# A change to a kernel

A Trainium2 kernel in raw Bass. Each change is traced through the code before it is run; then its result is given, and at the end why.

## The inputs

From the reference program:

~~~python
kernel_name = 'mk_flamingo_gated_d1_seqx_r8_5dbd93'
~~~

The reference program's inputs, by name, type and shape:

~~~text
x: float32 [8, 128, 256]
ctx_2048: float32 [8, 128, 256]
g_xattn: float32 [1]
g_ffn: float32 [1]
L0_xattn_ssm_kernel: float32 [16, 256]
L0_xattn_D: float32 [16]
L0_ffn_w_norm: float32 [256]
L0_ffn_w_router: float32 [256, 32]
L0_ffn_w_gate: float32 [32, 256, 176]
L0_ffn_w_up: float32 [32, 256, 176]
L0_ffn_w_down: float32 [32, 176, 256]
L0_ffn_sw_gate: float32 [256, 704]
L0_ffn_sw_up: float32 [256, 704]
L0_ffn_sw_down: float32 [704, 256]
L0_ffn_w_shared_gate: float32 [256, 1]
~~~

## The kernel

This version passes the check below. Parts that the changes do not touch are left out, as marked.

~~~python
import concourse.bass as bass
from concourse import mybir
from contextlib import ExitStack
F32, F32R, BF16, I32, U32 = mybir.dt.float32, mybir.dt.float32r, mybir.dt.bfloat16, mybir.dt.int32, mybir.dt.uint32
ALU, ACT, AX = mybir.AluOpType, mybir.ActivationFunctionType, mybir.AxisListType
def build(nc, x, ctx, g_xattn, g_ffn, ker, skip, w_norm, w_router, w_gate, w_up, w_down, sw_gate, sw_up,
          sw_down, w_sgate, out, filt_dram, slots_dram, yexp_dram):
    B, P, L = x.shape
    NHEAD = ker.shape[0]
    HD = P // NHEAD
    E, D, F = w_gate.shape
    FS = sw_gate.shape[1]
    TOPK, CAP = 4, 128
    EPS_LN, EPS_RMS = 1e-5, 1e-6
    GB = 2
    G = B // GB
    NB = L // P
    GC = NHEAD * GB * HD
    QH = 4
    UNITS = NB * NHEAD // QH
    HALF = F // 2
    NS = FS // F
    NR = E + 1
# ... lines 24 to 30 stand in the diff
        sb = lambda name, shape, dt=F32: es.enter_context(nc.sbuf_tensor(name, shape, dt))
        sem = lambda name: es.enter_context(nc.semaphore(name))
        bank = [es.enter_context(nc.psum_tensor(f"bank{i}", [P, 512], F32)) for i in range(8)]
        ident = sb("ident", [P, P])
        before = sb("before", [P, P], BF16)
        ones = sb("ones", [P, P], BF16)
        expert_no = sb("expert_no", [P, E])
        filt_pad = sb("filt_pad", [NHEAD, P + L])
        skip_sb = sb("skip_sb", [NHEAD, 1])
        gates = sb("gates", [P, 2])
# ... lines 41 to 43 left out
        wnc = sb("wnc", [P, 2])
        wr = sb("wr", [P, 2, NR])
        wsg = sb("wsg", [P, 2])
        x_sb = sb("x_sb", [P, B, L])
        ctx_sb = sb("ctx_sb", [P, B, L])
        ctx_rev = sb("ctx_rev", [P, 2, GB, NB, P])
        q_sb = sb("q_sb", [P, 2, GB, L])
        stats = sb("stats", [P, B, 6])
        mv = sb("mv", [P, B, 2])
        ve = sb("ve", [P, B])
        sd = sb("sd", [P, B])
        rq = sb("rq", [P, B])
        nbq = sb("nbq", [P, B])
        cT = sb("cT", [P, 2, NB, GC])
        qT = sb("qT", [P, G, NB, GC])
# ... lines 59 to 61 left out
        oT = sb("oT", [P, 2, NB, GC])
        stats2 = sb("stats2", [P, GB, 6])
        mv2 = sb("mv2", [P, GB, 2])
        rv_in = sb("rv_in", [P, 2, GB])
        rv_sd = sb("rv_sd", [P, 2, GB])
# ... lines 67 to 73 stand in the diff
        onehot = sb("onehot", [P, GB, TOPK, E])
        chosen = sb("chosen", [P, B, E], BF16)
        pick = sb("pick", [P, GB, TOPK, E])
        posc, dropf = (sb(n, [P, GB, TOPK]) for n in ("posc", "dropf"))
        pos, kept, rowf, wtmp = (sb(n, [P, B, TOPK]) for n in ("pos", "kept", "rowf", "wtmp"))
        sumr, rsum, den, rden = (sb(n, [P, B]) for n in ("sumr", "rsum", "den", "rden"))
        row_put = sb("row_put", [P, B * TOPK], I32)
        row_get = sb("row_get", [P, B * TOPK], I32)
        w_tok = sb("w_tok", [P, B, TOPK])
        w_sh = sb("w_sh", [P, B])
        sgu = [sb(n, [P, 2, 2, FS], F32R) for n in ("sgu_hi", "sgu_lo")]
        sdn = [sb(n, [HALF, NS, 2, D], F32R) for n in ("sdn_hi", "sdn_lo")]
# ... lines 86 to 88 left out
        wdn = sb("wdn", [HALF, 2 * RW, 2, D])
# ... lines 90 to 93 left out
        sdn_raw = wdn[:].rearrange("p r c d -> p (r c d)")[:, 0:NS * 2 * D].rearrange("p (s c d) -> p s c d", s=NS, c=2)
        toep_flat = toep[:].rearrange("p h l -> p (h l)")
        xe = toep_flat[:, 0:2 * RX * D].rearrange("p (n d) -> p n d", d=D)
        ye = toep_flat[:, 2 * RX * D:4 * RX * D].rearrange("p (n d) -> p n d", d=D)
        xeT = toep_flat[:, 4 * RX * D:4 * RX * D + 4 * P].rearrange("p (u c t) -> p u c t", u=2, c=2)
        aT = toep_flat[0:HALF, 4 * RX * D + 4 * P:4 * RX * D + 8 * P].rearrange("p (u c t) -> p u c t", u=2, c=2)
        back = kv[:].rearrange("p g m h n -> p (g m h n)")[:, 0:B * TOPK * D].rearrange("p (t k d) -> p t k d", t=B, k=TOPK)
        def sems(names):
            return [sem(n) for n in names.split()]
        in_filt, in_gates, in_small, in_shared, filt_out, slots_zeroed, rows_put, out_done = sems(
            "in_filt in_gates in_small in_shared filt_out slots_zeroed rows_put out_done")
        in_ctx = [sem(f"in_ctx{g}") for g in range(G)]
        in_x = [sem(f"in_x{g}") for g in range(G)]
# ... lines 107 to 110 left out
        in_back = [sem(f"in_back{i}") for i in range(2)]
        pool_step, consts, filt_ready, tanh_ready, gate_ready, wr_ready, split_hi, split_lo = sems(
            "pool_step consts filt_ready tanh_ready gate_ready wr_ready split_hi split_lo")
# ... lines 114 to 119 left out
        xt_done, xt_ready, gu_done, silu_done, a_ready, at_done, at_ready, dn_done, y_ready = sems(
            "xt_done xt_ready gu_done silu_done a_ready at_done at_ready dn_done y_ready")
        xs_hi_ready, xs_ready, sgu_done, ssilu_done, sa_ready, sat_done, sat_hi, sat_ready, sdn_done, sy_read = sems(
            "xs_hi_ready xs_ready sgu_done ssilu_done sa_ready sat_done sat_hi sat_ready sdn_done sy_read")
        added, tile_ready = sems("added tile_ready")
        B_OUT = bank[2]
        B_XT = bank[7]
        B_LOG = B_RANK = bank[3]
# ... lines 128 to 130 left out
        def after(eng, semaphore, count, least):
            if not isinstance(count, int) or count >= least:
                eng.wait_ge(semaphore, count)
        block = es.enter_context(nc.Block())
        def w_load(eng, pair, slot):
            two = lambda w: w.rearrange("(n e) r f -> n e r f", e=2)[bass.ds(pair, 1)].rearrange(
# ... lines 137 to 140 left out
        pair_rows = lambda t, pair: t.rearrange("(n e c) d -> n c e d", e=2, c=CAP)[bass.ds(pair, 1)].rearrange(
            "n c e d -> c (n e) d")
        @block.sync
        def _(sp):
            grp = lambda t, g: t[GB * g:GB * (g + 1)].rearrange("b p n -> p b n")
            sp.dma_start(filt_pad[:, P:], ker).then_inc(in_filt, 16)
            sp.dma_start(ctx_sb[:, 0:GB], grp(ctx, 0)).then_inc(in_ctx[0], 16)
            sp.dma_start(x_sb[:, 0:GB], grp(x, 0)).then_inc(in_x[0], 16)
            sp.wait_ge(filt_ready, 1)
            sp.dma_start(filt_dram, filt_pad[:]).then_inc(filt_out, 16)
            sp.dma_start(ctx_sb[:, GB:2 * GB], grp(ctx, 1)).then_inc(in_ctx[1], 16)
            sp.dma_start(x_sb[:, GB:2 * GB], grp(x, 1)).then_inc(in_x[1], 16)
            sp.wait_ge(filt_out, 16)
            for n in range(NHEAD // QH):
                sp.dma_start(toep[:, n * QH:(n + 1) * QH], bass.AP(
                    tensor=filt_dram.tensor, offset=1 + n * QH * (P + L), ap=[[1, P], [P + L, QH], [1, L]])).then_inc(in_toep[n], 16)
                if n < G - 2:
                    sp.dma_start(ctx_sb[:, GB * (n + 2):GB * (n + 3)], grp(ctx, n + 2)).then_inc(in_ctx[n + 2], 16)
                    sp.dma_start(x_sb[:, GB * (n + 2):GB * (n + 3)], grp(x, n + 2)).then_inc(in_x[n + 2], 16)
            sp.dma_start(sgu_raw[:, 0].rearrange("p c f -> p (c f)"), sw_gate.rearrange("(p c) f -> p (c f)", c=2)).then_inc(in_shared, 16)
            sp.dma_start(sgu_raw[:, 1].rearrange("p c f -> p (c f)"), sw_up.rearrange("(p c) f -> p (c f)", c=2)).then_inc(in_shared, 16)
# ... lines 162 to 168 stand in the diff
            sp.wait_ge(rows_put, 16 * B * TOPK)
            def load_rows(pair, slot):
                sp.dma_start(xe[:, 2 * slot:2 * slot + 2], pair_rows(slots_dram, pair)).then_inc(in_xe[slot], 16)
            for pair in range(RX):
                load_rows(pair, pair)
            def pair_step(t, u, load_x=True, load_w=True, store=True):
                if load_x:
                    sp.wait_ge(xt_done, t * 2 + 2)
                    load_rows(t + 2, u % RX)
                if load_w:
                    sp.wait_ge(dn_done, t * 2)
                    w_load(sp, t + RW - 1, (u + RW - 1) % RW)
                if store:
                    n = (u + 1) % RX
                    sp.wait_ge(y_ready, t * 2)
                    sp.dma_start(pair_rows(yexp_dram, t - 1), ye[:, 2 * n:2 * n + 2]).then_inc(y_out[n], 16)
            NP = E // 2
            pair_step(0, 0, load_w=False, store=False)
            with sp.Fori(0, (NP - RW) // RW) as i:
                for u in range(RW):
# ... lines 189 to 199 stand in the diff
                half = cT[:, g % 2, m, hh * GC // 2:(hh + 1) * GC // 2].rearrange("p (n i) -> p n i", i=HD)
                n = GC // 2 // HD
                eng.tensor_tensor(
                    kv[:, g % 2, m, hh * NHEAD // 2:(hh + 1) * NHEAD // 2].rearrange("p h (b j i) -> p (h b) j i", b=GB, j=HD),
                    half.unsqueeze(3).broadcast_to((P, n, HD, HD)),
                    half.unsqueeze(2).broadcast_to((P, n, HD, HD)), ALU.mult).then_inc(done, 1)
        @block.gpsimd
# ... lines 207 to 213 stand in the diff
                                    pattern=[[-1, P]], channel_multiplier=1).then_inc(consts, 1)
            nc.gpsimd.affine_select(out=before[:], in_=before[:], compare_op=ALU.is_ge, fill=1.0, base=0,
                                    pattern=[[-1, P]], channel_multiplier=1).then_inc(consts, 1)
            nc.gpsimd.iota(expert_no[:], [[1, E]], base=0, channel_multiplier=0,
# ... lines 218 to 224 left out
            def scatter(p):
                pool.wait_ge(route_ready, p + 1)
                for b in range(GB * p, GB * (p + 1)):
                    for k in range(TOPK):
                        c = b * TOPK + k
                        nc.gpsimd.indirect_dma_start(
                            slots_dram, bass.IndirectOffsetOnAxis(ap=row_put[:, c:c + 1], axis=0), z[:, b, :], None,
                            bounds_check=E * CAP - 1, oob_is_err=False).then_inc(rows_put, 16)
# ... lines 233 to 242 left out
            pool.wait_ge(slots_zeroed, 16)
            for p in range(G):
                scatter(p)
            for n in range(RX):
                pool.wait_ge(y_out[n], 16 * (E // 2 // RX))
            for t in range(B):
                if t >= 2:
                    pool.wait_ge(in_back[t % 2], 16 * TOPK * (t // 2))
                for k in range(TOPK):
                    c = t * TOPK + k
                    nc.gpsimd.indirect_dma_start(back[:, t, k], None, yexp_dram, bass.IndirectOffsetOnAxis(
                        ap=row_get[:, c:c + 1], axis=0)).then_inc(in_back[t % 2], 16)
        @block.scalar
        def _(act):
# ... lines 257 to 267 stand in the diff
                    act.wait_ge(t_in, 2 * (g - 2) + 1)
                A(ctx_rev[:, g % 2].rearrange("p b m t -> p (b m) t"),
                  ctx_sb[:, GB * g:GB * (g + 1)].rearrange("p b (m t) -> p (b m) t", m=NB)[:, :, ::-1], ACT.Copy).then_inc(rev_ready, 1)
            def root(n, gs):
                act.wait_ge(ve_ready, n)
                A(sd[:, gs], ve[:, gs], ACT.Sqrt).then_inc(sd_ready, 1)
            def normalise(g):
# ... lines 275 to 277 left out
                for j in range(GB):
                    b = GB * g + j
                    A(q_sb[:, g % 2, j], x_sb[:, b], ACT.Identity, bias=nbq[:, b:b + 1], scale=rq[:, b:b + 1]).then_inc(q_ready, 1)
# ... lines 281 to 288 left out
                    A(dst[:, m].rearrange("p (h b i) -> p b h i", b=GB, i=hb),
                      prep_bank(g, n)[:, m * GB * P:(m + 1) * GB * P].rearrange("p (b h i) -> p b h i", b=GB, i=hb),
                      ACT.Copy).then_inc(t_out, 1)
            act.wait_ge(dve_step, 1)
# ... lines 293 to 298 stand in the diff
            transposed_out(0, 1)
            transposed_out(1, 0)
            act.wait_ge(in_gates, 32)
            A(tanh_g[:], gates[:], ACT.Tanh).then_inc(tanh_ready, 1)
            reverse(2)
            root(2, slice(GB, B))
# ... lines 305 to 316 left out
            act.wait_ge(in_small, 16 * 3)
            A(wr[:, :, E], wsg[:], ACT.Copy).then_inc(wr_ready, 1)
# ... lines 319 to 326 left out
            def base(p):
                act.wait_ge(gain_ready, 2 * (p + 1))
                for j in range(GB):
                    A(x_sb[:, GB * p + j], B_OUT[:, j * L:(j + 1) * L], ACT.Identity, bias=b_bias[:, j:j + 1],
                      scale=b_scale[:, j:j + 1]).then_inc(base_ready, 1)
            def rows_T_out(p):
                act.wait_ge(xnT_out, p + 1)
                for c in range(2):
                    A(xnT[:, GB * p:GB * (p + 1), c], B_XT[:].rearrange("p (b c t) -> p b c t", b=GB, c=2)[:, :, c], ACT.Copy,
                      scale=wnc[:, c:c + 1]).then_inc(xnT_ready, 1)
            def exps():
                act.wait_ge(arg_ready, G)
                A(ex[:], arg[:], ACT.Exp).then_inc(ex_ready, 1)
            def stage(t, u):
                after(act, sgu_done, NS * (t - 1), NS)
                A(xs[0][:, u].rearrange("p c t -> p (c t)"), xnT[:, bass.ds(t, 1)].rearrange("p o c t -> p (o c t)"),
                  ACT.Copy).then_inc(xs_hi_ready, 1)
            def sh_silu(v, u):
                act.wait_ge(sgu_done, v + 1)
                after(act, sa_ready, v - 1, 1)
                A(act_g[:, u], bank[u][:, 0:F], ACT.Silu).then_inc(ssilu_done, 1)
            def sh_aT(v, u):
                act.wait_ge(sat_done, v + 1)
                after(act, sdn_done, v - 1, 1)
                A(aS[0][:, u].rearrange("p c t -> p (c t)"), bank[4 + u][0:HALF, 0:2 * P], ACT.Copy).then_inc(sat_hi, 1)
            for p in range(G - 1):
                if p == G - 2:
                    stage(0, 0)
                    stage(1, 1)
                roots(p)
# ... lines 357 to 379 stand in the diff
                for c in range(2):
                    A(xeT[:, u, c], bank[2 + u][:, c * P:(c + 1) * P], ACT.Copy, scale=wnc[:, c:c + 1]).then_inc(xt_ready, 1)
            def ex_silu(e, u):
                act.wait_ge(gu_done, e + 1)
                if isinstance(e, int) and e < 2:
                    act.wait_ge(sa_ready, FILL * NS)
                else:
                    act.wait_ge(a_ready, e - 1)
                A(act_g[:, u], bank[u][:, 0:F], ACT.Silu).then_inc(silu_done, 1)
            def ex_y(e, pair, n):
# ... lines 390 to 392 left out
                A(ye[:, n], bank[6 + n % 2][:, 0:D], ACT.Copy).then_inc(y_ready, 1)
            def ex_step(t, pair, c, xt=True, gu=True, y=True):
                if xt:
                    ex_xT(t + 1, (c + 1) % 2)
                if gu:
                    ex_silu(t, c % 2)
                if y:
                    ex_y(t - 2, pair - 1, (c - 2) % (2 * RX))
            ex_xT(0, 0)
            for t in range(FIRST):
                ex_step(t, t // 2, t, y=t >= 2)
            with act.Fori(0, (E - UN) // UN) as i:
                for u in range(UN):
# ... lines 406 to 427 stand in the diff
            V = nc.vector
            steps = [0]
            def step(ins):
                steps[0] += 1
                ins.then_inc(dve_step, 1)
            def settle():
                dve.wait_ge(dve_step, steps[0])
            step(V.memset(filt_pad[:, 0:P], 0.0))
            settle()
            dve.wait_ge(in_filt, 32)
            V.tensor_tensor(filt_pad[:, P:P + 1], filt_pad[:, P:P + 1], skip_sb[:], ALU.add).then_inc(filt_ready, 1)
            def q_stats(g):
                dve.wait_ge(in_x[g], 16)
                for b in range(GB * g, GB * (g + 1)):
                    step(V.bn_stats(stats[:, b], x_sb[:, b]))
            def q_ask(first, last):
                gs = slice(GB * first, GB * (last + 1))
                settle()
                for b in range(gs.start, gs.stop):
                    step(V.bn_aggr(mv[:, b], stats[:, b]))
                settle()
                V.tensor_scalar(ve[:, gs], mv[:, gs, 1], EPS_LN, None, ALU.add).then_inc(ve_ready, 1)
            def q_scales(n, first, last):
                gs = slice(GB * first, GB * (last + 1))
                dve.wait_ge(sd_ready, n)
                step(V.reciprocal(rq[:, gs], sd[:, gs]))
                settle()
                V.scalar_tensor_tensor(out=nbq[:, gs], in0=mv[:, gs, 0], scalar=-1.0, in1=rq[:, gs], op0=ALU.mult,
                                       op1=ALU.mult).then_inc(rq_ready, 1)
            def unit_mul(g, n):
# ... lines 458 to 466 left out
                V.tensor_tensor(prod[:, v % 3].rearrange("p (n j i) -> p n j i", j=HD, i=HD),
                                unit_bank[v % NUB][:].rearrange("p (n j i) -> p n j i", j=HD, i=HD),
                                q.unsqueeze(2).broadcast_to((P, ncols, HD, HD)), ALU.mult).then_inc(unit_read, 1)
            def unit_sum(g, n):
# ... lines 471 to 473 left out
                V.tensor_reduce(oT[:, g % 2, lb].rearrange("p (b n) -> p b n", b=GB)[:, :, hq * QH * HD:(hq + 1) * QH * HD],
                                prod[:, v % 3].rearrange("p (b n i) -> p b n i", b=GB, i=HD), AX.X, ALU.add).then_inc(oT_ready, 1)
            def out_stats(p):
                dve.wait_ge(oT_out, p + 1)
                for j in range(GB):
                    step(V.bn_stats(stats2[:, j], B_OUT[:, j * L:(j + 1) * L]))
# ... lines 480 to 483 left out
                V.tensor_scalar(rv_in[:, 0], mv2[:, :, 1], EPS_LN, None, ALU.add).then_inc(rv_ask, 1)
                V.tensor_scalar(rv_in[:, 1], mv2[:, :, 1], 1.0 + EPS_RMS, EPS_LN * EPS_RMS, ALU.mult, ALU.add).then_inc(rv_ask, 1)
            def norms(p):
# ... lines 487 to 491 left out
                V.scalar_tensor_tensor(out=z_bias[:], in0=mv2[:, :, 0], scalar=-1.0, in1=rv[:, 1], op0=ALU.mult,
                                       op1=ALU.mult).then_inc(norm_ready, 1)
# ... lines 494 to 497 left out
                V.tensor_scalar(b_scale[:], b_gain[:], 1.0, None, ALU.add).then_inc(gain_ready, 1)
                V.scalar_tensor_tensor(out=b_bias[:], in0=mv2[:, :, 0], scalar=-1.0, in1=b_gain[:], op0=ALU.mult,
                                       op1=ALU.mult).then_inc(gain_ready, 1)
            def choose(p):
# ... lines 502 to 517 left out
                with nc.allow_low_precision(reason="counts of at most one"):
                    V.tensor_reduce(chosen[:, ps], onehot[:].rearrange("p b k e -> p b e k"), AX.X, ALU.add).then_inc(chosen_ready, 1)
            def place(p):
# ... lines 521 to 523 left out
                step(V.tensor_tensor(pick[:], onehot[:], rank[:, :, 0:E].unsqueeze(2).broadcast_to((P, GB, TOPK, E)), ALU.mult))
                settle()
                step(V.tensor_reduce(pos[:, ps], pick[:], AX.X, ALU.add))
                settle()
                step(V.tensor_scalar(posc[:], pos[:, ps], float(CAP - 1), None, ALU.min))
                step(V.tensor_scalar(dropf[:], pos[:, ps], float(CAP), SKIP_ROW, ALU.is_ge, ALU.mult))
                settle()
                step(V.scalar_tensor_tensor(out=rowf[:, ps], in0=topi[:, :, 0:TOPK], scalar=float(CAP), in1=posc[:],
                                            op0=ALU.mult, op1=ALU.add))
                settle()
                V.tensor_tensor(row_put[:, GB * TOPK * p:GB * TOPK * (p + 1)].rearrange("p (b k) -> p b k", b=GB), rowf[:, ps],
                                dropf[:], ALU.add).then_inc(route_ready, 1)
            def weights():
                step(V.tensor_copy(row_get[:].rearrange("p (b k) -> p b k", b=B), rowf[:]))
                step(V.tensor_scalar(kept[:], pos[:], float(CAP), None, ALU.is_lt))
                dve.wait_ge(ex_ready, 1)
                step(V.tensor_reduce(sumr[:], ex[:, :, 0:E], AX.X, ALU.add))
                step(V.tensor_scalar(den[:], ex[:, :, E], 1.0, None, ALU.add))
                settle()
                step(V.scalar_tensor_tensor(out=wtmp[:], in0=ex[:, :, NR:], scalar=tanh_g[:, 1:2], in1=kept[:], op0=ALU.mult, op1=ALU.mult))
                step(V.reciprocal(rsum[:], sumr[:]))
                step(V.reciprocal(rden[:], den[:]))
                settle()
                step(V.tensor_scalar(w_sh[:], rden[:], tanh_g[:, 1:2], None, ALU.mult))
                step(V.tensor_tensor(w_tok[:], wtmp[:], rsum[:].unsqueeze(2).broadcast_to((P, B, TOPK)), ALU.mult))
                settle()
            def stage_lo(t, u):
                dve.wait_ge(xs_hi_ready, t + 1)
                V.tensor_tensor(xs[1][:, u].rearrange("p c t -> p (c t)"), xnT[:, bass.ds(t, 1)].rearrange("p o c t -> p (o c t)"),
                                xs[0][:, u].rearrange("p c t -> p (c t)").bitcast(F32), ALU.subtract).then_inc(xs_ready, 1)
            def sh_mul(v, u):
                dve.wait_ge(ssilu_done, v + 1)
                after(dve, sat_done, v - 1, 1)
                V.tensor_tensor(act_u[:, u], act_g[:, u], bank[u][:, F:2 * F], ALU.mult).then_inc(sa_ready, 1)
            def sh_aT(v, u):
                dve.wait_ge(sat_hi, v + 1)
                V.tensor_tensor(aS[1][:, u].rearrange("p c t -> p (c t)"), bank[4 + u][0:HALF, 0:2 * P],
                                aS[0][:, u].rearrange("p c t -> p (c t)").bitcast(F32), ALU.subtract).then_inc(sat_ready, 1)
            def sh_y(t, u):
                dve.wait_ge(sdn_done, t * NS + NS)
                row = x_sb[:, bass.ds(t, 1)].rearrange("p o n -> p (o n)")
                V.scalar_tensor_tensor(out=row, in0=bank[6 + u][:, 0:D], scalar=w_sh[:, bass.ds(t, 1)], in1=row,
                                       op0=ALU.mult, op1=ALU.add).then_inc(sy_read, 1)
            q_stats(0)
            q_ask(0, 0)
            q_scales(1, 0, 0)
# ... lines 570 to 625 stand in the diff
                V.tensor_tensor(act_u[:, u], act_g[:, u], bank[u][:, F:2 * F], ALU.mult).then_inc(a_ready, 1)
            def ex_aT(e, u):
# ... lines 628 to 634 stand in the diff
                ex_aT(t - 1, (t - 1) % 2)
            with dve.Fori(0, (E - 4) // 2) as i:
                for u in range(2):
# ... lines 638 to 679 stand in the diff
            pe.wait_ge(consts, 4)
            def prepare_T(g, n):
                pe.wait_ge(q_ready, GB * (g + 1)) if n else pe.wait_ge(rev_ready, g + 1)
                if g >= 2:
                    pe.wait_ge(t_out, 4 * (g - 2) + 2 * (n + 1))
                for m in range(NB):
                    for j in range(GB):
                        src = q_sb[:, g % 2, j, m * P:(m + 1) * P] if n else ctx_rev[:, g % 2, j, m]
                        last = T.transpose(prep_bank(g, n)[:, (m * GB + j) * P:(m * GB + j + 1) * P], src, ident[:])
                last.then_inc(t_in, 1)
            def unit(g, n):
# ... lines 691 to 700 left out
                for h in range(QH):
                    head = hq * QH + h
                    for m in range(lb + 1):
                        o = unit_bank[v % NUB][:].rearrange("p (b h n) -> p b h n", b=GB, h=QH)[:, :, h]
                        last = T.matmul(o, toep[:, head, (lb - m) * P:(lb - m + 1) * P],
                                        kv[:, g % 2, m, head].rearrange("p (b n) -> p b n", b=GB), start=(m == 0), stop=(m == lb))
                last.then_inc(unit_done, 1)
            def out_T(p):
                if p == 0:
                    pe.wait_ge(t_out, 4 * G)
                    pe.wait_ge(gate_ready, 1)
                else:
                    pe.wait_ge(base_ready, GB * p)
                T.matmul(B_OUT[:], ident[:], x_sb[:, GB * p:GB * (p + 1)].rearrange("p b l -> p (b l)"), start=True, stop=False)
                pe.wait_ge(oT_ready, UNITS * (p + 1))
                for j in range(GB):
                    for lb in range(NB):
                        last = T.matmul(B_OUT[:, (j * NB + lb) * P:(j * NB + lb + 1) * P],
                                        oT[:, p % 2, lb, j * P:(j + 1) * P], gate_ident[:], start=False,
                                        stop=(j == GB - 1 and lb == NB - 1))
                last.then_inc(oT_out, 1)
            def rows_T(p):
                pe.wait_ge(z_ready, GB * (p + 1))
                for j in range(GB):
                    for c in range(2):
                        last = T.transpose(B_XT[:, (j * 2 + c) * P:(j * 2 + c + 1) * P],
                                           z[:, GB * p + j].rearrange("p (d c) -> p c d", c=2)[:, c], ident[:])
                last.then_inc(xnT_out, 1)
            def logits(p):
                pe.wait_ge(xnT_ready, 2 * (p + 1))
                pe.wait_ge(wr_ready, 1)
                if p:
                    pe.wait_ge(route_ready, p)
                for j in range(GB):
                    for c in range(2):
                        last = T.matmul(B_LOG[:, j * 64:j * 64 + NR], xnT[:, GB * p + j, c], wr[:, c], start=(c == 0), stop=(c == 1))
                last.then_inc(logits_done, 1)
            def ranks(p):
                pe.wait_ge(chosen_ready, p + 1)
                for j in range(GB):
                    b = GB * p + j
                    o = B_RANK[:, j * 64:j * 64 + E]
                    for s in range(b):
                        T.matmul(o, ones[:], chosen[:, s], start=(s == 0), stop=False)
                    last = T.matmul(o, before[:], chosen[:, b], start=(b == 0), stop=True)
                last.then_inc(rank_done, 1)
            PARTS = ((0, 0), (0, 1), (1, 0))
            def sh_gu(v, u, par, s):
                after(pe, sa_ready, v - 1, 1)
                for c in range(2):
                    for n, (a, w) in enumerate(PARTS):
                        last = T.matmul(bank[u][:, 0:2 * F].rearrange("p (n f) -> p n f", n=2), xs[a][:, par, c],
                                        sgu[w][:, :, c, s * F:(s + 1) * F], start=(c == 0 and n == 0), stop=(c == 1 and n == 2))
                last.then_inc(sgu_done, 1)
            def sh_at(v, u):
                pe.wait_ge(sa_ready, v + 1)
                after(pe, sat_ready, v - 1, 1)
                for c in range(2):
                    last = T.transpose(bank[4 + u][0:HALF, c * P:(c + 1) * P],
                                       act_u[:, u].rearrange("p (f c) -> p c f", c=2)[:, c], ident[:])
                last.then_inc(sat_done, 1)
            def sh_dn(t, v, u, par, s):
                pe.wait_ge(sat_ready, v + 1)
                if s == 0:
                    after(pe, sy_read, t - 1, 1)
                for c in range(2):
                    for n, (a, w) in enumerate(PARTS):
# ... lines 768 to 786 stand in the diff
                sh_at(v - 1, 1)
                sh_dn(t, v - 1, 1, par, NS - 1)
            prepare_T(0, 0)
            prepare_T(0, 1)
            prepare_T(1, 0)
            for g in range(G):
                for n in range(UNITS):
                    unit(g, n)
                    if g == 0 and n == 4:
                        prepare_T(1, 1)
                        prepare_T(2, 0)
                    if g == 0 and n == 6:
                        prepare_T(2, 1)
# ... lines 800 to 810 stand in the diff
            rows_T(G - 2)
            logits(G - 2)
# ... lines 813 to 828 stand in the diff
                if n % 2 == 0:
                    pe.wait_ge(in_xe[slot], (pair - slot) * (16 // RX) + 16)
                after(pe, xt_ready, e * 2 - 2, 1)
                for c in range(2):
                    last = T.transpose(bank[2 + n % 2][:, c * P:(c + 1) * P], xe[:, n].rearrange("p (d c) -> p c d", c=2)[:, c], ident[:])
                last.then_inc(xt_done, 1)
            def ex_gu(e, pair, n):
# ... lines 836 to 839 left out
                if isinstance(e, int) and e < 2:
                    pe.wait_ge(sa_ready, FILL * NS)
                else:
                    pe.wait_ge(a_ready, e - 1)
                for c in range(2):
                    last = T.matmul(bank[u][:, 0:2 * F].rearrange("p (n f) -> p n f", n=2), xeT[:, u, c], wgu[:, n, :, c, :],
                                    start=(c == 0), stop=(c == 1))
                last.then_inc(gu_done, 1)
            def ex_at(e, n):
                u = n % 2
                pe.wait_ge(a_ready, e + 1)
                if isinstance(e, int) and e < 2:
                    pe.wait_ge(sat_ready, FILL * NS)
                else:
                    pe.wait_ge(at_ready, e - 1)
                for c in range(2):
                    last = T.transpose(bank[4 + u][0:HALF, c * P:(c + 1) * P],
                                       act_u[:, u].rearrange("p (f c) -> p c f", c=2)[:, c], ident[:])
                last.then_inc(at_done, 1)
            def ex_dn(e, n):
                u = n % 2
                pe.wait_ge(at_ready, e + 1)
                if isinstance(e, int) and e < 2:
                    pe.wait_ge(sy_read, FILL)
                else:
                    pe.wait_ge(y_ready, e - 1)
                for c in range(2):
                    last = T.matmul(bank[6 + u][:, 0:D], aT[:, u, c], wdn[:, n, c], start=(c == 0), stop=(c == 1))
                last.then_inc(dn_done, 1)
            def ex_step(t, pair, c):
                if not isinstance(t, int) or t + 1 < E:
                    ex_xt(t + 1, pair + (c % 2), (c + 1) % (2 * RX))
                if not isinstance(t, int) or t < E:
                    ex_gu(t, pair, c)
                if not isinstance(t, int) or t >= 2:
                    ex_dn(t - 2, (c - 2) % UN)
                if not isinstance(t, int) or 1 <= t <= E:
                    ex_at(t - 1, (c - 1) % UN)
            ex_xt(0, 0, 0)
            for t in range(FIRST):
                ex_step(t, t // 2, t)
# ... lines 881 to 895 stand in the diff
        "L0_ffn_w_shared_gate"]
def kernel(**inputs):
    import numpy as np
    import concourse.bacc as bacc
# ... lines 900 to 918 left out
~~~

## The check

Each version is built for the chip and then run in the instruction-level simulator with its race detector on. The run must end, and the outputs must be finite and agree with the reference within bounds. A version can fail by a data race, a semaphore race, a deadlock, NaN or inf, wrong values, a read of memory that it has not written, or a refusal by the build. The simulator fills memory that was never written with NaN and refuses most reads of bytes that still belong to an earlier tile.

## Change 1, to the kernel above

~~~diff
--- before.py
+++ after.py
@@ -24,7 +24,7 @@
     RW, RX = 4, 2
     UN = 2 * RW
     FIRST = 6
-    FILL = 3
+    FILL = 2
     ZROWS = E * CAP // P
     SKIP_ROW = 8192.0
     with ExitStack() as es:
@@ -67,7 +67,8 @@
         rv = sb("rv", [P, 2, GB])
         z_bias, b_scale, b_bias, b_gain = (sb(n, [P, GB]) for n in ("z_bias", "b_scale", "b_bias", "b_gain"))
         z = sb("z", [P, B, D])
-        xnT = sb("xnT", [P, B + 1, 2, P])
+        xnT = sb("xnT", [P, B, 2, P])
+        zeros = sb("zeros", [P, D])
         top = sb("top", [P, GB, 8])
         topi = sb("topi", [P, GB, 8], U32)
         arg = sb("arg", [P, B, NR + TOPK])
@@ -162,7 +163,7 @@
             sp.dma_start(sdn_raw.rearrange("p s c d -> p s (c d)"), sw_down.rearrange("(s p c) d -> p s (c d)", s=NS, c=2)).then_inc(in_shared, 16)
             sp.wait_ge(pool_step, 3)
             sp.dma_start(slots_dram.rearrange("(p r) d -> p r d", r=ZROWS),
-                         xnT[:, B].rearrange("p c t -> p (c t)").unsqueeze(1).broadcast_to((P, ZROWS, D))).then_inc(slots_zeroed, 16)
+                         zeros[:].unsqueeze(1).broadcast_to((P, ZROWS, D))).then_inc(slots_zeroed, 16)
             sp.wait_ge(split_lo, 2)
             for pair in range(RW):
                 w_load(sp, pair, pair)
@@ -189,11 +190,14 @@
                     pair_step(i * RW + (1 + u), (1 + u) % RW)
             for t in range(NP - RW + 1, NP + 1):
                 pair_step(t, t % RW, load_x=t + 2 < NP, load_w=t + RW - 1 < NP)
-            with sp.Fori(0, B // 2) as i:
-                for u in range(2):
-                    sp.wait_ge(tile_ready, i * 2 + (u + 1))
-                    sp.dma_start(out[bass.ds(i * 2 + u, 1)].rearrange("o p n -> p (o n)"),
-                                 x_sb[:, bass.ds(i * 2 + u, 1)].rearrange("p o n -> p (o n)")).then_inc(out_done, 16)
+            def store_tile(t):
+                sp.dma_start(out[bass.ds(t, 1)].rearrange("o p n -> p (o n)"),
+                             x_sb[:, bass.ds(t, 1)].rearrange("p o n -> p (o n)")).then_inc(out_done, 16)
+            with sp.Fori(0, B - 1) as t:
+                sp.wait_ge(tile_ready, t + 1)
+                store_tile(t)
+            sp.wait_ge(sy_read, B)
+            store_tile(B - 1)
             sp.wait_ge(out_done, 16 * B)
         def products(eng, g, hh, done):
             for m in range(NB):
@@ -207,7 +211,7 @@
         def _(pool):
             nc.gpsimd.memset(ident[:], 0.0).then_inc(pool_step, 1)
             nc.gpsimd.memset(before[:], 0.0).then_inc(pool_step, 1)
-            nc.gpsimd.memset(xnT[:, B], 0.0).then_inc(pool_step, 1)
+            nc.gpsimd.memset(zeros[:], 0.0).then_inc(pool_step, 1)
             nc.gpsimd.memset(ones[:], 1.0).then_inc(consts, 1)
             pool.wait_ge(pool_step, 3)
             nc.gpsimd.affine_select(out=ident[:], in_=ident[:], compare_op=ALU.not_equal, fill=1.0, base=0,
@@ -257,11 +261,6 @@
             A = nc.scalar.activation
             bc = lambda ap, n: bass.AP(tensor=ap.tensor, offset=ap.offset, ap=[[0, P], [1, n]])
             act.dma_start(skip_sb[:], skip.rearrange("(h o) -> h o", o=1)).then_inc(in_filt, 16)
-            act.dma_start(gates[:, 0:1], bc(g_xattn, 1)).then_inc(in_gates, 16)
-            act.dma_start(gates[:, 1:2], bc(g_ffn, 1)).then_inc(in_gates, 16)
-            act.dma_start(wnc[:], w_norm.rearrange("(p c) -> p c", c=2)).then_inc(in_small, 16)
-            act.dma_start(wr[:, :, 0:E], w_router.rearrange("(p c) e -> p c e", c=2)).then_inc(in_small, 16)
-            act.dma_start(wsg[:], w_sgate.rearrange("(p c) e -> p (c e)", c=2)).then_inc(in_small, 16)
             def reverse(g):
                 act.wait_ge(in_ctx[g], 16)
                 if g >= 2:
@@ -293,6 +292,11 @@
             A(primed[:], filt_pad[:, 0:1], ACT.Sqrt)
             reverse(0)
             transposed_out(0, 0)
+            act.dma_start(gates[:, 0:1], bc(g_xattn, 1)).then_inc(in_gates, 16)
+            act.dma_start(gates[:, 1:2], bc(g_ffn, 1)).then_inc(in_gates, 16)
+            act.dma_start(wnc[:], w_norm.rearrange("(p c) -> p c", c=2)).then_inc(in_small, 16)
+            act.dma_start(wr[:, :, 0:E], w_router.rearrange("(p c) e -> p c e", c=2)).then_inc(in_small, 16)
+            act.dma_start(wsg[:], w_sgate.rearrange("(p c) e -> p (c e)", c=2)).then_inc(in_small, 16)
             root(1, slice(0, GB))
             normalise(0)
             reverse(1)
@@ -357,23 +361,18 @@
                 rows(p)
                 base(p)
                 rows_T_out(p)
-            sh_silu(0, 0)
-            sh_silu(1, 1)
-            sh_aT(0, 0)
             roots(G - 1)
-            sh_aT(1, 1)
             rows(G - 1)
-            sh_silu(2, 0)
             rows_T_out(G - 1)
             base(G - 1)
-            sh_silu(3, 1)
-            sh_aT(2, 0)
-            exps()
-            stage(2, 0)
-            for v in range(NS, FILL * NS):
+            sh_silu(0, 0)
+            for v in range(1, FILL * NS):
                 sh_silu(v, v % 2)
                 sh_aT(v - 1, 1 - v % 2)
             sh_aT(FILL * NS - 1, 1)
+            exps()
+            stage(FILL, FILL % 2)
+            stage(FILL + 1, (FILL + 1) % 2)
             def ex_xT(e, u):
                 act.wait_ge(xt_done, e + 1)
                 after(act, gu_done, e - 1, 1)
@@ -406,22 +405,23 @@
                     ex_step(i * UN + (FIRST + u), i * (UN // 2) + (FIRST + u) // 2, (FIRST + u) % UN)
             for t in range(E - UN + FIRST, E + 2):
                 ex_step(t, t // 2, t % UN, xt=t + 1 < E, gu=t < E)
-            act.wait_ge(a_ready, E)
-            stage(FILL, FILL % 2)
-            stage(FILL + 1, (FILL + 1) % 2)
-            for s in range(NS):
+                if t == E:
+                    act.wait_ge(a_ready, E)
+                    sh_silu(FILL * NS, 0)
+            for s in range(1, NS):
                 v = FILL * NS + s
                 sh_silu(v, s % 2)
-                if s:
-                    sh_aT(v - 1, (s - 1) % 2)
-            with act.Fori(0, (B - FILL - 1) // 2) as i:
+                sh_aT(v - 1, (s - 1) % 2)
+            def sh_tile(t, par, more):
+                for s in range(NS):
+                    sh_silu(t * NS + s, s % 2)
+                    sh_aT(t * NS + (s - 1), (s + 1) % 2)
+                    if s == 0 and more:
+                        stage(t + 1, 1 - par)
+            with act.Fori(0, (B - FILL - 2) // 2) as i:
                 for u in range(2):
-                    for s in range(NS):
-                        v = i * (2 * NS) + ((FILL + 1 + u) * NS + s)
-                        sh_silu(v, s % 2)
-                        sh_aT(v - 1, (s + 1) % 2)
-                        if s == 0:
-                            stage(i * 2 + (FILL + 2 + u), (FILL + u) % 2)
+                    sh_tile(i * 2 + (FILL + 1 + u), (FILL + 1 + u) % 2, True)
+            sh_tile(B - 1, (B - 1) % 2, False)
             sh_aT(B * NS - 1, 1)
         @block.vector
         def _(dve):
@@ -570,56 +570,48 @@
             dve.wait_ge(t_out, 2)
             products(V, 0, 0, kv0_ready)
             q_stats(1)
+            q_stats(2)
             for g in range(G):
                 for n in range(UNITS):
                     unit_mul(g, n)
                     if g or n:
                         unit_sum(g, n - 1) if n else unit_sum(g - 1, UNITS - 1)
-                    if g == 0 and n == 1:
-                        q_stats(2)
-                    if g == 0 and n == 2:
+                    if g == 0 and n == 0:
                         q_stats(3)
                         q_ask(1, G - 1)
-                    if g == 0 and n == 4:
+                    if g == 0 and n == 1:
                         q_scales(2, 1, G - 1)
                     if g == 0 and n == 6:
                         dve.wait_ge(tanh_ready, 1)
                         V.tensor_scalar(gate_ident[:], ident[:], tanh_g[:, 0:1], None, ALU.mult).then_inc(gate_ready, 1)
-                    if g >= 2 and n == 0:
+                    if g >= 2 and n == 1:
                         place(g - 2)
-                    if g and n == 1:
+                    if g and n == 2:
                         out_stats(g - 1)
-                    if g and n == 3:
+                    if g and n == 4:
                         norms(g - 1)
-                    if g and n == 6:
+                    if g and n == 7:
                         choose(g - 1)
-                    if g == G - 1 and n == 2:
+                    if g == G - 1 and n == 5:
                         stage_lo(0, 0)
+                        stage_lo(1, 1)
             unit_sum(G - 1, UNITS - 1)
-            sh_mul(0, 0)
             place(G - 2)
             out_stats(G - 1)
-            sh_aT(0, 0)
-            sh_mul(1, 1)
             norms(G - 1)
-            sh_aT(1, 1)
-            sh_mul(2, 0)
-            stage_lo(1, 1)
             choose(G - 1)
-            sh_aT(2, 0)
-            sh_mul(3, 1)
+            sh_mul(0, 0)
             place(G - 1)
+            for v in range(1, FILL * NS):
+                sh_mul(v, v % 2)
+                sh_aT(v - 1, 1 - v % 2)
+            sh_aT(FILL * NS - 1, 1)
             weights()
             dve.wait_ge(base_ready, GB * G)
-            for v in range(NS, FILL * NS):
-                t, s = v // NS, v % NS
-                sh_mul(v, v % 2)
-                sh_aT(v - 1, 1 - v % 2)
-                if s == 1:
-                    sh_y(t - 1, (t - 1) % 2)
-                if v == NS + 2:
-                    stage_lo(2, 0)
-            sh_aT(FILL * NS - 1, 1)
+            for t in range(FILL):
+                sh_y(t, t % 2)
+            stage_lo(FILL, FILL % 2)
+            stage_lo(FILL + 1, (FILL + 1) % 2)
             def ex_mul(e, u):
                 dve.wait_ge(silu_done, e + 1)
                 after(dve, at_done, e - 1, 1)
@@ -628,7 +620,6 @@
                 dve.wait_ge(at_done, e + 1)
                 after(dve, dn_done, e - 1, 1)
                 V.tensor_copy(aT[:, u].rearrange("p c t -> p (c t)"), bank[4 + u][0:HALF, 0:2 * P]).then_inc(at_ready, 1)
-            sh_y(FILL - 1, (FILL - 1) % 2)
             ex_mul(0, 0)
             for t in range(1, 4):
                 ex_mul(t, t % 2)
@@ -638,42 +629,44 @@
                     ex_mul(i * 2 + (4 + u), u)
                     ex_aT(i * 2 + (3 + u), 1 - u)
             ex_aT(E - 1, 1)
-            def add_rows(t, u):
-                dve.wait_ge(in_back[u], (t - u) * (16 * TOPK // 2) + 16 * TOPK)
+            def add_row(t, u, k):
+                if k == 0:
+                    dve.wait_ge(in_back[u], (t - u) * (16 * TOPK // 2) + 16 * TOPK)
+                    if not isinstance(t, int) or t < B - 1:
+                        dve.wait_ge(sy_read, t + 1)
+                else:
+                    dve.wait_ge(added, t * (TOPK - 1) + k)
                 row = x_sb[:, bass.ds(t, 1)].rearrange("p o n -> p (o n)")
-                for k in range(TOPK):
-                    if k:
-                        dve.wait_ge(added, t * (TOPK - 1) + k)
-                    ins = V.scalar_tensor_tensor(out=row, in0=back[:, bass.ds(t, 1), k].rearrange("p o n -> p (o n)"),
-                                                 scalar=w_tok[:, bass.ds(t, 1), k:k + 1].rearrange("p o k -> p (o k)"),
-                                                 in1=row, op0=ALU.mult, op1=ALU.add)
-                    ins.then_inc(added if k < TOPK - 1 else tile_ready, 1)
-            stage_lo(FILL, FILL % 2)
-            stage_lo(FILL + 1, (FILL + 1) % 2)
-            dve.wait_ge(sy_read, FILL)
-            for s in range(NS):
+                last = k == TOPK - 1 and not (isinstance(t, int) and t == B - 1)
+                V.scalar_tensor_tensor(out=row, in0=back[:, bass.ds(t, 1), k].rearrange("p o n -> p (o n)"),
+                                       scalar=w_tok[:, bass.ds(t, 1), k:k + 1].rearrange("p o k -> p (o k)"),
+                                       in1=row, op0=ALU.mult, op1=ALU.add).then_inc(tile_ready if last else added, 1)
+            def sh_tile(t, par, more):
+                for s in range(NS):
+                    sh_mul(t * NS + s, s % 2)
+                    sh_aT(t * NS + (s - 1), (s + 1) % 2)
+                    if s == 0 and more:
+                        stage_lo(t + 1, 1 - par)
+                    if s == 1:
+                        sh_y(t - 1, 1 - par)
+                    add_row(t - (FILL + 1), (par + FILL + 1) % 2, s)
+                    if not more:
+                        add_row(t - FILL, (par + FILL) % 2, s)
+            sh_mul(FILL * NS, 0)
+            for s in range(1, NS):
                 v = FILL * NS + s
                 sh_mul(v, s % 2)
-                if s:
-                    sh_aT(v - 1, (s - 1) % 2)
-            with dve.Fori(0, (B - FILL - 1) // 2) as i:
+                sh_aT(v - 1, (s - 1) % 2)
+            with dve.Fori(0, (B - FILL - 2) // 2) as i:
                 for u in range(2):
-                    t = i * 2 + (FILL + 1 + u)
-                    for s in range(NS):
-                        sh_mul(t * NS + s, s % 2)
-                        sh_aT(t * NS + s - 1, (s + 1) % 2)
-                        if s == 0:
-                            stage_lo(i * 2 + (FILL + 2 + u), (FILL + u) % 2)
-                        if s == 1:
-                            sh_y(t - 1, (FILL + u) % 2)
-                    dve.wait_ge(sy_read, t)
-                    add_rows(i * 2 + u, u)
+                    sh_tile(i * 2 + (FILL + 1 + u), (FILL + 1 + u) % 2, True)
+            sh_tile(B - 1, (B - 1) % 2, False)
             sh_aT(B * NS - 1, 1)
-            for t in range(B - FILL - 1, B - 1):
-                add_rows(t, t % 2)
+            for t in range(B - FILL, B):
+                for k in range(TOPK):
+                    add_row(t, t % 2, k)
+            dve.wait_ge(added, B * (TOPK - 1) + 1)
             sh_y(B - 1, (B - 1) % 2)
-            dve.wait_ge(sy_read, B)
-            add_rows(B - 1, (B - 1) % 2)
         @block.tensor
         def _(pe):
             T = nc.tensor
@@ -768,19 +761,19 @@
                         last = T.matmul(bank[6 + par][:, 0:D], aS[a][:, u, c], sdn[w][:, s, c], start=(s == 0 and c == 0 and n == 0),
                                         stop=(s == NS - 1 and c == 1 and n == 2))
                 last.then_inc(sdn_done, 1)
-            def sh_unit(t, par, s, first, between=None):
+            def sh_unit(t, par, s, first, between=()):
                 v = t * NS + s
                 if s == 0:
                     pe.wait_ge(xs_ready, t + 1)
                 sh_gu(v, s % 2, par, s)
-                if between:
-                    between(G - 1)
+                for step in between:
+                    step(G - 1)
+                if s >= 1 or not first:
+                    sh_at(v - 1, (s - 1) % 2)
                 if s >= 2:
                     sh_dn(t, v - 2, s % 2, par, s - 2)
                 elif not first:
                     sh_dn(t - 1, v - 2, s % 2, 1 - par, s + 2)
-                if s >= 1 or not first:
-                    sh_at(v - 1, (s - 1) % 2)
             def sh_end(t, par):
                 v = (t + 1) * NS
                 sh_dn(t, v - 2, 0, par, NS - 2)
@@ -800,11 +793,11 @@
                         prepare_T(3, 0)
                     if g == 1 and n == 0:
                         prepare_T(3, 1)
-                    if g >= 2 and n == 0:
+                    if g >= 2 and n == 1:
                         rows_T(g - 2)
-                    if g >= 2 and n == 1:
+                    if g >= 2 and n == 2:
                         logits(g - 2)
-                    if g >= 2 and n == 3:
+                    if g >= 2 and n == 4:
                         ranks(g - 2)
                     if g and n == 3:
                         out_T(g - 1)
@@ -813,16 +806,11 @@
             ranks(G - 2)
             pe.wait_ge(split_lo, 2)
             pe.wait_ge(unit_read, UNITS * G - 3)
-            sh_unit(0, 0, 0, True)
+            sh_unit(0, 0, 0, True, between=(out_T,))
             pe.wait_ge(unit_read, UNITS * G)
-            sh_unit(0, 0, 1, True)
-            out_T(G - 1)
-            sh_unit(0, 0, 2, True)
-            sh_unit(0, 0, 3, True, between=rows_T)
-            logits(G - 1)
-            for t in range(1, FILL):
-                for s in range(NS):
-                    sh_unit(t, t % 2, s, False, between=ranks if t == 1 and s == 0 else None)
+            sh_unit(0, 0, 1, True, between=(rows_T, logits, ranks))
+            for v in range(2, FILL * NS):
+                sh_unit(v // NS, v // NS % 2, v % NS, v < NS)
             sh_end(FILL - 1, (FILL - 1) % 2)
             def ex_xt(e, pair, n):
                 slot = n // 2
@@ -881,15 +869,21 @@
             with pe.Fori(0, (E - UN) // UN) as i:
                 for u in range(UN):
                     ex_step(i * UN + (FIRST + u), i * (UN // 2) + (FIRST + u) // 2, (FIRST + u) % UN)
-            for t in range(E - UN + FIRST, E + 2):
+            for t in range(E - UN + FIRST, E + 1):
                 ex_step(t, t // 2, t % UN)
+            pe.wait_ge(a_ready, E)
+            sh_unit(FILL, FILL % 2, 0, True)
+            ex_step(E + 1, (E + 1) // 2, (E + 1) % UN)
+            sh_unit(FILL, FILL % 2, 1, True)
             pe.wait_ge(y_ready, E)
-            for s in range(NS):
-                sh_unit(FILL, FILL % 2, s, True)
-            with pe.Fori(0, (B - FILL - 1) // 2) as i:
+            sh_unit(FILL, FILL % 2, 2, True)
+            sh_unit(FILL, FILL % 2, 3, True)
+            with pe.Fori(0, (B - FILL - 2) // 2) as i:
                 for u in range(2):
                     for s in range(NS):
                         sh_unit(i * 2 + (FILL + 1 + u), (FILL + 1 + u) % 2, s, False)
+            for s in range(NS):
+                sh_unit(B - 1, (B - 1) % 2, s, False)
             sh_end(B - 1, (B - 1) % 2)
 _INS = ["x", "ctx_2048", "g_xattn", "g_ffn", "L0_xattn_ssm_kernel", "L0_xattn_D", "L0_ffn_w_norm", "L0_ffn_w_router",
         "L0_ffn_w_gate", "L0_ffn_w_up", "L0_ffn_w_down", "L0_ffn_sw_gate", "L0_ffn_sw_up", "L0_ffn_sw_down",
~~~

### Trace

1. The hunks, in order:
   - FILL goes 3→2.
   - xnT loses row B; new SBUF tile `zeros` [P, D] feeds the slots_dram clearing DMA, and the pool memset moves to it.
   - SP output: `Fori(0, B-1)` on tile_ready, then the last tile on `sy_read` B.
   - Scalar: gates, wnc, wr and wsg DMAs move after `transposed_out(0, 0)`; the shared units run after rows/base of the last group; exps and stage(2), stage(3) come before the experts; `sh_silu(8)` sits inside the expert tail; `sh_tile` is new.
   - Vector: q_stats, place, out_stats, norms, choose and stage_lo move; `add_row` (sems in_back, sy_read, added, tile_ready) is interleaved in `sh_tile`.
   - Tensor: sh_at before sh_dn; rows_T/logits/ranks one unit later; out_T(3), rows_T, logits, ranks through `between`; the tail is mixed with ex_step (banks 0, 1, 4-7).

2. Sizes. prepare_T(3, ·), n up to 7 and s = 0..3 in the removed calls point to G = 4, B = 8, UNITS = 8, NS = 4; TOPK = 4. What follows about `added` is also checked with B left symbolic.

3. `zeros`. It is written by `memset(zeros[:], 0.0).then_inc(pool_step, 1)`, the third pool_step increment; SP has `wait_ge(pool_step, 3)` before the DMA. Does anything still read xnT[:, 8]? Scalar stages t+1 for t = 3..6, so 7 at most. This closes. Space is moved, not added.

4. Moved input DMAs. `wait_ge(in_gates, 32)` and `wait_ge(in_small, 16 * 3)` still follow them on the same queue. Nothing on that queue before them waits for those semaphores, so this closes.

5. Attention loop. DVE place(g-2) at n = 1 needs ranks(g-2), now after unit(g,4) and after out_T(g-1) on PE. At that point unit_read = 8g+2 and unit_sum(g-1,7) has run at n = 0, so oT_ready has reached 8g as out_T asks. base_ready GB(g-1) comes from norms(g-2) at (g-1,4). unit(g,4) is v = 8g+4; the old pair (place n=0, ranks n=3) had the same distance of three units, so the hidden bank count that allowed it allows this. choose(g-2) at (g-1,7) against logits(g-2) at (g,2) also keeps its old distance. q_scales(2) at n = 1 waits on root(2), whose ve_ready came at n = 0. No cycle appears in the printed lines.

6. End of group 3. PE: gu(0), out_T(3), gu(1), rows_T(3), logits(3), ranks(3), at(0). Scalar: roots, rows, rows_T_out, base, then silu(0). DVE: place(2), out_stats(3), norms(3), choose(3), mul(0), place(3). logits(3) needs route_ready 3, from place(2). ranks(3) needs chosen_ready 4, from choose(3). at(0) needs sa_ready 1, from mul(0) after silu(0). All are reachable.

7. Shared pipeline order. at(v-1) waits sa_ready v and sat_ready v-2; dn(v-2) waits sat_ready v-1; Scalar aT(v-1) waits sdn_done v-2, issued at unit v-1. For v = 2: at(1) needs sa_ready 2, dn(0) needs sat_ready 1; both come. At v = 7 and sh_end the counts reach 8, matching `FILL * NS`. sh_y(0) and sh_y(1) give sy_read 2, matching the FILL wait in ex_dn.

8. Expert tail. PE: ex_step(E), wait a_ready E, gu(8) in bank 0, ex_dn(E-1), gu(9), at(8), wait y_ready E, then dn(8) in bank 6. Scalar runs ex_y(E-2), silu(8), ex_y(E-1), silu(9), so y_ready E is reachable. Bank 4 is free through at_ready E inside ex_dn(E-1). This closes.

9. `add_row` in the Fori. t = 3, 4, 5, 6 gives tiles 0, 1, 2, 3 with u = 0, 1, 0, 1. The in_back waits are 64, 64, 128, 128. `added` rises on k = 0, 1, 2; k = 3 goes to tile_ready. Tile 0: k = 1 waits 1, k = 2 waits 2, k = 3 waits 3. Tile 3: k = 1 waits 10 with 10 issued. After the loop, added = 4·3 = 12.

10. `sh_tile(B - 1, (B - 1) % 2, False)`: t = 7, par = 1. Each s runs add_row(4, 0, s), and `if not more: add_row(t - FILL, ...)` runs add_row(5, 1, s). Does `added, t * (TOPK - 1) + k` survive two interleaved tiles?
    - s = 0: add_row(4, k=0) brings added to 13; add_row(5, k=0) brings it to 14.
    - s = 1: add_row(4, k=1) waits 13, passes, and brings it to 15. add_row(5, k=1) takes the `else` branch: `wait_ge(added, 5 * 3 + 1)` = 16.
    
    Only 15 increments have been issued. The formula assumes tile 4's three are all in before tile 5 begins, yet tile 4's k = 2 add comes at s = 2, behind this wait on the same in-order Vector stream.

11. Can another engine supply the sixteenth? The only `added` increments are `.then_inc(tile_ready if last else added, 1)` in add_row; pool, SP, Scalar and PE never raise it in the printed lines. Symbolically: 3(B-4) before the final tile, plus 3, against 3(B-3)+1 = 3(B-4)+4. The shortfall is one for any B, so the assumed B does not matter.

12. Consequences. DVE never reaches mul(30) at s = 2, so Scalar and PE stall on sa_ready, and SP stalls in its Fori at tile_ready 5, as tile 4's k = 3 add is never issued. The final `sy_read` B wait and the last store are not reached.

13. Weighing. Steps 3 to 8 show no earlier race or bad read in the printed lines. The wait for 16 in step 10 is certain on every schedule. The forecast is a hang in the last shared tile.

Verdict before the run: it deadlocks (chance of passing: 2 in 100).

### Result

The version deadlocked.

~~~text
DeadlockException: Deadlock detected!
simulate(): machine quiescent with 6 timeline(s) still parked — deadlock:
  Core 0: DVE waits for an instruction of its own.
  The program has branches, so an instruction said to be still to come may never run.
  Core 0: DVE is stuck at I-1802 (TensorScalarPtr, kernel.py:641): added (Sem185) is 15 and must be >= 16. DVE I-1802 (TensorScalarPtr, kernel.py:641) would add 1, but DVE is stuck at it; 9 more instructions would add to it.
  Core 0: PE is stuck at I-3081 (EventSemaphore, just before kernel.py:752): sa_ready (Sem179) is 30 and must be >= 31. DVE I-1805 (TensorTensor, kernel.py:557) would add 1, but comes 2 instructions after I-1802, where DVE is stuck; 1 more instruction would add to it.
  Core 0: ACT is stuck at I-998 (EventSemaphore, just before kernel.py:355): sat_done (Sem180) is 30 and must be >= 31. PE I-3083 (Matmult, kernel.py:752) would add 1, but comes 2 instructions after I-3081, where PE is stuck; 1 more instruction would add to it.
  Core 0: SP is stuck at I-3141 (FusedRegOps, just before kernel.py:194): tile_ready (Sem186) is 4 and must be >= 5. DVE I-1818 (TensorScalarPtr, kernel.py:641) would add 1, but comes 9 instructions after I-1802, where DVE is stuck; 2 more instructions would add to it.
  Core 0: PL is stuck at I-3123 (EventSemaphore, just after kernel.py:257): barrier_Pool_Activation_PE_DVE_SP_gather (Sem96) is 0 and must be >= 4. SP I-3120 (Drain, just after kernel.py:194) would add 1, but comes 6 instructions after I-3141, where SP is stuck; 3 more instructions would add to it.
~~~

## Trying a fix

Step 10 found it: DVE's `added` is 15 and must be >= 16, the k = 1 add of tile 5. The waits require whole tiles in order. Two adds per s can therefore walk tile 4 completely, then tile 5, leaving the counts intact.

~~~diff
--- before.py
+++ after.py
@@ -650,7 +650,10 @@
                     if s == 1:
                         sh_y(t - 1, 1 - par)
-                    add_row(t - (FILL + 1), (par + FILL + 1) % 2, s)
-                    if not more:
-                        add_row(t - FILL, (par + FILL) % 2, s)
+                    if more:
+                        add_row(t - (FILL + 1), (par + FILL + 1) % 2, s)
+                    else:
+                        for j in (2 * s, 2 * s + 1):
+                            d = j // TOPK
+                            add_row(t - (FILL + 1) + d, (par + FILL + 1 + d) % 2, j % TOPK)
             sh_mul(FILL * NS, 0)
             for s in range(1, NS):
~~~

Tile 4 raises `added` to 15 by s = 1, and tile 5 raises it from 15 to 18 at s = 2 and 3, after `sh_y(6)`. Tiles 6 and 7 end at 21 and 25, the final wait's count; `tile_ready` reaches 7. The remaining risk is a race or wrong value in the previously unreached tail and last store, but its printed waits hold, so a pass is likely. Chance of passing: 90 in 100.

The patched version passed the check.

The pass confirms the two-per-step walk: `added` reaches 18 after tile 5 and 25 before `sh_y(B - 1, (B - 1) % 2)`, and the tail and last store hold in the simulator; the patched version was not run on a chip. It cures the fault without loosening a wait. It gives up only the alternation of tiles 4 and 5, so consecutive adds now mostly depend on one another. The loop over tiles 6 and 7 needs no mending.

## Why change 1 failed

A wait for a count can be met only by increments that can be issued before it is passed. The formula `t * (TOPK - 1) + k` assumes that every earlier tile has made its three `added` increments. Before the change, `add_rows` did a whole tile at each call, in tile order, and that kept the formula true.

The rule comes from the code and the message. The Trainium skill's page "Debugging Trainium Hangs" names unsatisfiable semaphore waits as a hang cause, so a chip would hang too (not run).

The trace in hindsight. The forecast was right. Step 10 decided it, and step 11 confirmed that no other stream supplies the missing increment.

One slip, in step 12: "Scalar and PE stall on sa_ready". Only PE is stuck there. ACT is stuck on `sat_done`, 30 where 31 is needed, because PE's next transpose is withheld.

Step 5 rests on left-out lines for the unit bank count and the waits in `choose`. The run got past the attention loop and the experts, and the patched version passed, which settles those doubts for the simulator.

To carry over. When a change interleaves chains that share one counting semaphore, list the increments in the new issue order and recompute each wait. A count formula written for finished predecessors can wait on an instruction behind it in the same stream.
